# A change to a kernel

A Trainium2 kernel in raw Bass. Each change is traced through the code before it is run; then its result is given, and at the end why.

## The inputs

From the reference program:

~~~python
kernel_name = 'mk_xattn_ffn_d2_seqx_r4_28ab5e'
~~~

The reference program's inputs, by name, type and shape:

~~~text
x: float32 [4, 512, 256]
ctx_1024: float32 [4, 512, 256]
L0_xattn_Wq: float32 [256, 256]
L0_xattn_bq: float32 [256]
L0_xattn_Wk: float32 [256, 256]
L0_xattn_bk: float32 [256]
L0_xattn_Wv: float32 [256, 256]
L0_xattn_bv: float32 [256]
L0_xattn_Er: float32 [512, 16]
L0_ffn_ln1_w: float32 [256]
L0_ffn_ln1_b: float32 [256]
L0_ffn_ln2_w: float32 [256]
L0_ffn_ln2_b: float32 [256]
L0_ffn_Wqkv: float32 [256, 768]
L0_ffn_bqkv: float32 [768]
L0_ffn_Wo: float32 [256, 256]
L0_ffn_bo: float32 [256]
L0_ffn_gate_W: float32 [256, 8]
L0_ffn_fc1_w: float32 [8, 1024, 256]
L0_ffn_fc1_b: float32 [8, 1024]
L0_ffn_fc2_w: float32 [8, 256, 1024]
L0_ffn_fc2_b: float32 [8, 256]
L1_xattn_Wq: float32 [256, 16, 64]
L1_xattn_bq: float32 [16, 64]
L1_xattn_Wk: float32 [256, 16, 64]
L1_xattn_bk: float32 [16, 64]
L1_xattn_Wv: float32 [256, 16, 64]
L1_xattn_bv: float32 [16, 64]
L1_xattn_Wo: float32 [16, 64, 256]
L1_xattn_bo: float32 [256]
L1_ffn_router_w: float32 [16, 256]
L1_ffn_router_b: float32 [16]
L1_ffn_expert_w: float32 [16, 256, 256]
~~~

## The kernel

This version passes the check below. Parts that the changes do not touch are left out, as marked.

~~~python
from contextlib import ExitStack
import concourse.bass as bass
from concourse import mybir
ALU = mybir.AluOpType
ACT = mybir.ActivationFunctionType
AX = mybir.AxisListType
F32 = mybir.dt.float32
F32R = mybir.dt.float32r
BF16 = mybir.dt.bfloat16
I32 = mybir.dt.int32
P = 128
D = 256
DK = D // P
B, S = 4, 512
T = B * S
TB = T // P
RT = S // P
H0, DH0 = 16, 16
HG = P // DH0
HH = H0 // HG
IT = P // HG
VW0 = DH0 + 1
# ... lines 23 to 26 left out
HP = H1 // 2
# ... lines 28 to 33 left out
LOW = -3e38
NT0 = TOP0 * T // P + E0
NTAB = TB + E0 * E0 + NT0 + E0
ORDER = (1, 2, 3, 0)
UNITS = [(r, t, RT // (r + 1)) for r in ORDER for t in range(0, 8, RT // (r + 1))]
NU = len(UNITS)
ALL_UNITS = [(hh, *u) for hh in range(HH) for u in UNITS]
NUA = len(ALL_UNITS)
GROUPS = [(hh, r) for hh in range(HH) for r in ORDER]
NG = len(GROUPS)
LAST_UNIT = [max(i for i, (hh, r, _, _) in enumerate(ALL_UNITS) if (hh, r) == g) for g in GROUPS]
PV_AT = [[] for _ in range(NUA + 3)]
for _g in range(NG):
    _first = LAST_UNIT[_g] + 3
    _n = max(LAST_UNIT[_g + 1] - LAST_UNIT[_g] - 1, 2) if _g + 1 < NG else 1
    for _h in range(HG):
# ... lines 50 to 59 stand in the diff
def build(nc, A, out):
    with ExitStack() as ctx:
        sem = lambda name: ctx.enter_context(nc.semaphore(name))
        base = nc.sbuf_base + 31 & ~31
        at = [base]
# ... lines 65 to 69 left out
        def place(name, shape, dt, o=None):
            n = 1
            for s in shape[1:]:
                n *= s
            nbytes = n * (2 if dt == BF16 else 4)
            return nc.alloc_sbuf_tensor_at(name, shape, dt, offset=region(nbytes) if o is None else o)
        KB = 1024
        X = place("X", [P, TB, D], F32)
        rQB = region(32 * KB)
        rKT = region(16 * KB)
        rR1 = region(32 * KB)
        NT = place("NT", [P, DK, T], F32)
        rVE = region(TB * H0 * VW0 * 4)
        rPT = region(28 * KB)
        Pb = place("Pb", [P, 4, S], F32)
        rW0 = region(6 * KB)
        rWF = region(8 * KB)
        rQS = region(8 * KB)
        nrm = place("nrm", [P, 4, D], F32)
        KT = place("KT", [P, HH, T], F32, rKT)
        VE = place("VE", [P, TB, H0, VW0], F32, rVE)
        RB = place("RB", [P, HH, S // 8, 8, HG], F32, rR1)
        CT0 = place("CT0", [P, DK, T], F32, rR1)
        Hs = place("Hs", [P, TB, D], F32, rR1)
        ON = place("ON", [P, TB, D], F32, rR1 + 16 * KB)
        QB = place("QB", [P, HH, S, HG], F32, rQB)
# ... lines 96 to 103 stand in the diff
        sel_f = place("sel_f", [P, HG, P], F32, rQB)
        mask_f = place("mask_f", [P, 8, P], F32, rQB + 4 * KB)
        EW = place("EW", [P, E0, (DK * F0 + FK * D)], F32, rQB)
        assert rPT + 16 * KB >= rQB + E0 * 16 * KB
        NM = place("NM", [P, TB, D], F32, rPT + 16 * KB)
        zero = place("zero", [P, 8, D], F32, rWF)
# ... lines 110 to 143 left out
        rows1 = place("rows1", [P, H1 * DH1 + D], F32, rW0)
# ... lines 145 to 153 left out
        idf = place("idf", [P, P], F32)
# ... lines 155 to 158 left out
        cols = place("cols", [P, NCOLS], F32)
        rows0 = place("rows0", [P, 3, D], F32)
        st = place("st", [P, TB, 6], F32)
        mv = place("mv", [P, TB, 2], F32)
        sd = place("sd", [P, TB], F32)
# ... lines 164 to 169 stand in the diff
        lg2 = place("lg2", [P, TB, E1 + 8], F32)
        top = place("top", [P, TB, 8], F32)
        gat = place("gat", [P, TB, E1], F32)
        gA = place("gA", [P, TB], F32)
        gB = place("gB", [P, TB], F32)
        gC = place("gC", [P, TB], F32)
# ... lines 176 to 185 stand in the diff
        g_full = [sem(f"g_full{i}") for i in range(2)]
        g_free = [sem(f"g_free{i}") for i in range(2)]
        chain = sem("dve_chain")
        s_out = sem("s_out")
        KV1 = HP + 2 * RT
# ... lines 191 to 197 stand in the diff
            n_use += n
        def slot(name, j, b=0, per=0):
            u = USE[name] + j
            return u % 2, u // 2 + b * (per // 2)
        def kv1_use(b):
            return ("kv1", 0, 0, 0) if isinstance(b, int) and b == 0 else ("p1", HP, b - 1, PER1)
        def wo1_at(final):
            return HP if final else HP + KV1
        def bank_for_write(eng, name, j, b=0, per=0):
            i, k = slot(name, j, b, per)
            eng.wait_ge(g_free[i], k)
            return G[i]
        def wrote(ins, name, j):
            ins.then_inc(g_full[slot(name, j)[0]], 1)
        def bank_for_read(eng, name, j, b=0, per=0):
            i, k = slot(name, j, b, per)
            eng.wait_ge(g_full[i], k + 1)
            return G[i]
        def has_read(ins, name, j):
            ins.then_inc(g_free[slot(name, j)[0]], 1)
# ... lines 218 to 220 left out
        def wait_all_stored(eng, name):
            u = USE[name] + N_USE[name]
            for i in range(2):
                eng.wait_ge(g_free[i], (u + 1 - i) // 2)
# ... lines 225 to 227 left out
        ln_sem = {t: {k: sem(f"ln{t}_{k}") for k in ("var", "sd", "nrm")} for t in range(5)}
        ln_sem["h"] = {k: sem(f"lnh_{k}") for k in ("var", "sd", "nrm")}
        class AttnSems:
            def __init__(self, tag):
                self.sc = sem(tag + "_scores")
                self.nm = sem(tag + "_negmax")
                self.ex = sem(tag + "_exp")
                self.tr = sem(tag + "_transposed")
                self.pt = sem(tag + "_pt")
                self.pv = sem(tag + "_pv")
# ... lines 238 to 244 stand in the diff
        s_xb = sem("x_plus_bo1")
        s_gate = sem("gates")
        s_e = {k: sem("moe0_" + k) for k in
               ("y", "x",
                "xt", "xT",
# ... lines 250 to 254 left out
        s_zero = sem("zero")
        s_xz = sem("pair_tokens_zeroed")
        s_xs = sem("pair_tokens")
        s_xin = [sem(f"moe0_xin{i}") for i in range(2)]
        s_yst = [sem(f"moe0_stored{i}") for i in range(2)]
        s_yp = [sem(f"pair_outputs{i}") for i in range(4)]
        s_rt = {k: sem("router_" + k) for k in ("mask", "in0", "exp0", "in1", "exp1")}
        s_y1 = sem("moe1_y")
        s_m1 = sem("moe1_acc")
        s_khi = sem("a1_keys_high")
        s_q1 = sem("a1_queries_split")
        s_lo = sem("moe1_tokens_split")
        s_wh = sem("moe1_weights_high")
        s_ws = sem("moe1_weights_split")
        SUMS = [(0, 0)]
        for tb in range(1, TB):
# ... lines 271 to 274 left out
        def _(sp):
            sp.dma_start(CT0[:], A["ctxT"].rearrange("(k p) t -> p k t", p=P)).then_inc(ld["ctx0"], 16)
            for i, w in enumerate(("wq0T", "wk0T", "wv0T")):
                sp.dma_start(W0[:, i], A[w].rearrange("(k p) n -> p k n", p=P)).then_inc(ld["w0"], 16)
            for dst, src in ((cols[:], A["cols"]), (idf[:], A["ident"]), (hm4[:], A["hm4"]), (hm8[:], A["hm8"]),
                             (sel_f[:], A["sel"]), (mask_f[:], A["maskc"])):
                sp.dma_start(dst, src).then_inc(ld["const"], 16)
            for i, r in enumerate(("bv0", "bvf", "bof")):
                sp.dma_start(rows0[:, i], A[r].partition_broadcast(P)).then_inc(ld["const"], 16)
            sp.dma_start(X[:], A["x"].rearrange("(t p) d -> p t d", p=P)).then_inc(ld["x"], 16)
            sp.wait_ge(s_er0, 1)
            for g in range(HG):
                sp.dma_start(ErS[DH0 * g:DH0 * g + DH0, g:g + S], A["ErT"]).then_inc(ld["er"], 16)
            sp.wait_ge(s_zero, 1)
# ... lines 289 to 296 stand in the diff
            sp.dma_start(rb_row[:], A["rb"].partition_broadcast(P)).then_inc(ld["late"], 16)
            sp.dma_start(B1[:], A["fc1b"]).then_inc(ld["late"], 16)
            def expert_weights(e):
                sp.dma_start(EW[:, e, 0:DK * F0].rearrange("p (k f) -> p k f", k=DK),
# ... lines 301 to 312 stand in the diff
            sp.dma_start(rconst[:], A["rconst"]).then_inc(ld["route"], 16)
            sp.dma_start(rtab[:], A["rtab"]).then_inc(ld["route"], 16)
            sp.wait_ge(s_xh, TB)
            sp.wait_ge(ln_sem[2]["nrm"], TB)
            expert_weights(3)
# ... lines 318 to 341 left out
            def context(b):
                sp.dma_start(CTb[:], A["ctxT"].rearrange("(k p) t -> p k t", p=P)[:, :, bass.ds(b * S, S)])\
                    .then_inc(ld["ctx1"], 16)
            context(0)
            for i, w, name in ((1, "wk1", "w1kv"), (2, "wv1", "w1kv"), (0, "wq1", "w1")):
                sp.dma_start(W1[:, i], A[w].rearrange("(k p) n -> p k n", p=P)).then_inc(ld[name], 16)
            sp.wait_ge(s_yst[0], 16 * (NT0 // 2))
            sp.wait_ge(s_yst[1], 16 * (NT0 // 2))
            sp.dma_start(rows1[:, 0:H1 * DH1], A["bv1"].partition_broadcast(P)).then_inc(ld["rows1"], 16)
            sp.dma_start(rows1[:, H1 * DH1:], A["bo1"].partition_broadcast(P)).then_inc(ld["rows1"], 16)
            sp.dma_start(WO1[:], A["wo1"].rearrange("(k p) n -> p k n", p=P)).then_inc(ld["w1"], 16)
            wait_all_written(sp, "kv1", 0)
            context(1)
            with sp.Fori(1, B - 1) as b:
                wait_all_written(sp, "p1", HP, b - 1, PER1)
# ... lines 357 to 369 left out
        def _(pool):
            nc.gpsimd.memset(ErS[:], 0.0).then_inc(s_er0, 1)
            nc.gpsimd.memset(eps_c[:], LN_EPS).then_inc(s_eps, 1)
            nc.gpsimd.memset(zero[:], 0.0).then_inc(s_zero, 1)
            pool.wait_ge(ld["const"], 16 * 9)
# ... lines 375 to 380 stand in the diff
            pool.wait_ge(s_xz, 16 * (NT0 // 8))
            pool.wait_ge(s_e["idx"], 2)
            for tb in range(TB):
                for i in range(TOP0):
                    pool.indirect_dma_start(xs, bass.IndirectOffsetOnAxis(pos[i][:, tb:tb + 1], 0), NM[:, tb, :],
# ... lines 386 to 393 left out
            pool.wait_ge(ld["rows1"], 32)
            for tb in range(TB):
                pool.wait_ge(ln_sem[3]["nrm"], tb + 1)
                nc.gpsimd.tensor_tensor(X[:, tb], X[:, tb], rows1[:, H1 * DH1:], ALU.add).then_inc(s_xb, 1)
# ... lines 398 to 403 left out
        def _(pe):
            mm = nc.tensor.matmul
            def project(bank, w, src, n, m=P):
                for k in range(DK):
                    last = mm(bank[0:m, 0:n], w(k), src(k), start=(k == 0), stop=(k == DK - 1))
                return last
            def keys_values(name, wk, wv, src_k, src_v):
                for hh in range(HH):
                    for b in range(B):
                        j = hh * B + b
                        bank = bank_for_write(pe, name, j)
                        wrote(project(bank, lambda k: wk(k, hh), lambda k: src_k(k, b), S), name, j)
                for tb in range(TB):
                    j = 8 + tb
                    bank = bank_for_write(pe, name, j)
                    wrote(project(bank, lambda k: src_v(k, tb), wv, D), name, j)
# ... lines 420 to 426 left out
            def queries0(name, hh, b, w):
                per, j = HH * (1 + HG if name == "q0" else 1), hh * (1 + HG if name == "q0" else 1)
                bank = bank_for_write(pe, name, j, b, per)
                wrote(project(bank, lambda k: w(k, hh), lambda k: NT[:, k, bass.ds(b * S, S)], S), name, j)
# ... lines 431 to 447 left out
            def attention0(a, b, rel, last):
                def scores(n):
# ... lines 450 to 458 left out
                    for i in range(tiles):
                        t = 8 * r + t0 + i
                        o, w = i * P * (r + 1), IT * (t + 1)
                        mm(SC[n % 3][:, o + r * P:o + r * P + P], idb[:], maskb[:, t % 8, :], start=True, stop=False,
                           skip_group_check=True)
# ... lines 464 to 470 left out
                    ins.then_inc(a.sc, 1)
                def transposes(n):
                    _, r, _, tiles = ALL_UNITS[n]
                    pe.wait_ge(a.ex, b * NUA + n + 1)
                    if n >= 2:
                        pe.wait_ge(a.pt, b * NUA + n - 1)
# ... lines 477 to 482 left out
                def values(g, h):
                    hh, r = GROUPS[g]
                    if h == 0:
                        pe.wait_ge(a.pt, b * NUA + LAST_UNIT[g] + 1)
                        if g:
                            pe.wait_ge(a.mu, b * NG + g)
                    for c in range(r + 1):
                        lhsT = PT[r % 2][:, c].rearrange("p s (i h) -> p (s i) h", h=HG)[:, :, h]
                        rhs = VE[:, bass.ds(b * RT + c, 1), hh * HG + h, :]
                        ins = mm(OB[:, h * VW0:h * VW0 + VW0], lhsT, rhs,
                                 start=(c == 0), stop=(c == r), skip_group_check=True)
                    if h == HG - 1:
                        ins.then_inc(a.pv, 1)
                for n in range(NUA + 3):
                    if n < NUA:
                        prepare0(rel, b, n, last)
                        scores(n)
                    if 2 <= n < NUA + 2:
                        transposes(n - 2)
# ... lines 502 to 508 stand in the diff
                        lambda k, b: CT0[:, k, b * S:b * S + S], lambda k, tb: CT0[:, k, tb * P:tb * P + P])
            pe.wait_ge(ld["const"], 16 * 9)
            ln_transposes(0, "ln0", lambda tb: nrm[:, tb % 4])
            pe.wait_ge(ld["er"], 16 * HG)
            pe.wait_ge(s_init, 5)
            queries0("q0", 0, 0, WQ0)
            for h in range(HG):
                repeat0(0, 0, h)
            with pe.Fori(0, B - 1) as b:
                attention0(at0, b, True, False)
# ... lines 519 to 534 stand in the diff
            for tb in range(TB):
                bank = bank_for_write(pe, "wo", tb)
                wait_stored(pe, "ont", tb)
                wrote(project(bank, lambda k: NT[:, k, tb * P:tb * P + P], lambda k: WO[:, k, :], D), "wo", tb)
            ln_transposes(2, "ln2", lambda tb: NM[:, tb])
            pe.wait_ge(ld["late"], 80)
# ... lines 541 to 547 left out
            pe.wait_ge(ld["route"], 32)
            pe.wait_ge(s_rt["mask"], 1)
            bank = bank_for_write(pe, "rank", 0)
            mm(bank[:, 0:(TB + 1) * E0], rconst[:, 0:P], msk[:].rearrange("p t e -> p (t e)"), start=True, stop=False,
               skip_group_check=True)
# ... lines 553 to 619 left out
            def keys_values1(b):
                name, at, turn, per = kv1_use(b)
# ... lines 622 to 637 left out
            def attention1(b, final=False):
# ... lines 639 to 660 left out
                def values(g):
                    p, r = divmod(g, 4)
                    pe.wait_ge(at1.pt, b * 64 + 2 * g + 2)
                    if g:
                        pe.wait_ge(at1.mu, b * 32 + g)
                    for h in range(2):
                        for c in range(RT):
                            lhsT = PT1[g % 2][:, c].rearrange("p (i h) -> p i h", h=2)[:, :, h]
                            last = mm(OB[:, h * VW1:h * VW1 + VW1], lhsT, V1[:, c, 2 * p + h, :],
                                      start=(c == 0), stop=(c == RT - 1), skip_group_check=True)
                    last.then_inc(at1.pv, 1)
# ... lines 672 to 731 left out
        def _(act):
            af = nc.scalar.activation
            def ln_part(t, name, w=None, bcol=None, transposed=True, split=False):
                act.wait_ge(ln_sem[t]["var"], 1)
                af(sd[:], mv[:, :, 1], ACT.Sqrt, bias=eps_c[:, 0:1]).then_inc(ln_sem[t]["sd"], 1)
                for tb in range(TB if transposed else 0):
# ... lines 738 to 740 left out
                    for k in range(DK):
                        if w is None:
                            last = af(NT[:, k, tb * P:tb * P + P], bank[:, k * P:k * P + P], ACT.Identity)
                        else:
                            last = af(NT[:, k, tb * P:tb * P + P], bank[:, k * P:k * P + P], ACT.Identity,
                                      scale=cols[:, w + k:w + k + 1], bias=cols[:, bcol + k:bcol + k + 1])
                    has_read(last, name, tb)
            def keys(name, bcol):
                for hh in range(HH):
                    for b in range(B):
                        bank = bank_for_read(act, name, hh * B + b)
                        ins = af(KT[:, hh, b * S:b * S + S], bank[:], ACT.Identity,
                                 bias=cols[:, bcol + hh:bcol + hh + 1])
                        has_read(ins, name, hh * B + b)
# ... lines 755 to 760 left out
            def attention0(a, b, rel, last):
                for n in range(NUA + 2):
                    if n < NUA:
                        _, r, _, tiles = ALL_UNITS[n]
                        if rel and n == Q_AT:
                            high_parts(1, b)
                        if rel and n == NU + Q_AT and not last:
                            high_parts(0, b + 1)
                        act.wait_ge(a.nm, b * NUA + n + 1)
                        if n >= 4:
                            act.wait_ge(a.tr, b * NUA + n - 3)
                        w = P * (r + 1)
                        for i in range(tiles):
                            c = n % 4 * 4 + i
                            ins = af(Pb[:, n % 4, i * w:i * w + w], SC[n % 3][:, i * w:i * w + w], ACT.Exp,
                                     bias=nm[:, c:c + 1])
                        ins.then_inc(a.ex, 1)
                    if n >= 2:
                        m = n - 2
                        hh, r, t0, tiles = ALL_UNITS[m]
                        g = GROUPS.index((hh, r))
                        act.wait_ge(a.tr, b * NUA + m + 1)
                        if t0 == 0 and g >= 2:
                            act.wait_ge(a.pv, b * NG + g - 1)
                        af(PT[r % 2][:, 0:r + 1, t0:t0 + tiles, :].rearrange("p c t q -> p c (t q)"),
                           TR[m % 2][:, 0:(r + 1) * tiles * P].rearrange("p (c q) -> p c q", c=r + 1),
                           ACT.Copy).then_inc(a.pt, 1)
            act.wait_ge(ld["const"], 16 * 9)
            keys("kv0", COLS["bk0"])
            act.wait_ge(s_eps, 1)
            ln_part(0, "ln0")
            high_parts(0, 0)
            with act.Fori(0, B - 1) as b:
                attention0(at0, b, True, False)
# ... lines 795 to 804 stand in the diff
                            ACT.Copy), "ont", tb)
            ln_part(2, "ln2", COLS["ln2w"], COLS["ln2b"])
            act.wait_ge(s_rt["in0"], 1)
            af(lg2[:, :, 0:E0], lg2[:, :, 0:E0], ACT.Exp).then_inc(s_rt["exp0"], 1)
            for i in range(4):
# ... lines 810 to 812 left out
            def tokens(j):
                act.wait_ge(s_e["xt"], j + 1)
                for k in range(DK):
                    w, bcol = COLS["ln2w"] + k, COLS["ln2b"] + k
                    last = af(xT[:, k, :], PS[0][:, k * P:k * P + P], ACT.Identity, scale=cols[:, w:w + 1],
                              bias=cols[:, bcol:bcol + 1])
                last.then_inc(s_e["xT"], 1)
            def moe0_tile(j, s, last=False):
# ... lines 821 to 823 left out
                for f in range(FK):
                    if f % 4 == 0:
                        act.wait_ge(s_e["tr"], 2 * j + 1 + f // 4)
                    ins = af(hT[:, f, :], PS[3 + f // 4][:, f % 4 * P:f % 4 * P + P], ACT.Gelu,
                             bias=b1c[s][:, f:f + 1])
# ... lines 829 to 837 left out
            def keys1(b):
                name, at, turn, per = kv1_use(b)
                for m in range(HP):
                    bank = bank_for_read(act, name, at + m, turn, per)
                    af(K1hi[:, m, :], bank[:], ACT.Identity,
                       bias=cols[:, COLS["bk1"] + m:COLS["bk1"] + m + 1]).then_inc(s_khi, 1)
# ... lines 844 to 875 left out
            af(lg2[:, :, 0:E1], lg2[:, :, 0:E1], ACT.Exp).then_inc(s_rt["exp1"], 1)
        @block.vector
        def _(dve):
# ... lines 879 to 884 left out
            def ln_part(t, name, src, dst, ready=None, first=0):
# ... lines 886 to 892 left out
                last.then_inc(ln_sem[t]["var"], 1)
                dve.wait_ge(ln_sem[t]["sd"], 1)
                link(v.reciprocal(rstd[:], sd[:]))
                for tb in range(TB):
                    if name and tb >= 4:
                        i, k = slot(name, tb - 4)
# ... lines 899 to 910 stand in the diff
                                              cols[:, bcol:bcol + 1], mask[:].unsqueeze(1).to_broadcast([P, n, m]),
                                              ALU.add, ALU.mult)
            def spread0(name, bcol, hh, b, part, parts):
                per, j = HH * (1 + HG if name == "q0" else 1), hh * (1 + HG if name == "q0" else 1)
                bank = bank_for_read(dve, name, j, b, per)
                if name == "q0":
                    dve.wait_ge(s_qhi, b * HH + hh + 1)
                n = S // parts
                ins = spread(QB[:, hh, part * n:part * n + n], bank[:, part * n:part * n + n], bcol + hh, hm4)
                if name == "qf" and part == parts - 1:
                    has_read(ins, name, j)
# ... lines 922 to 951 left out
            def normalised(a, dst, heads, width, g, b, per):
                dve.wait_ge(a.pv, b * per + g + 1)
                if g:
                    dve.wait_ge(a.mu, b * per + g)
                o = OB[:, 0:heads * width].rearrange("p (h w) -> p h w", w=width)
                v.reciprocal(rec[:, 0:heads], o[:, :, width - 1]).then_inc(a.rc, 1)
                dve.wait_ge(a.rc, b * per + g + 1)
                v.tensor_tensor(dst.rearrange("p (h w) -> p h w", w=width - 1), o[:, :, 0:width - 1],
                                rec[:, 0:heads].unsqueeze(2).to_broadcast([P, heads, width - 1]), ALU.mult)\
                    .then_inc(a.mu, 1)
            def attention0(a, b, to_x, last):
                def output(g):
                    hh, r = GROUPS[g]
                    off = (b * RT + r) * D + hh * P
                    if to_x:
                        if g:
                            dve.wait_ge(a.o, b * NG + g)
                        normalised(a, tmp[:], HG, VW0, g, b, NG)
                        dve.wait_ge(a.mu, b * NG + g + 1)
                        x = X[:].rearrange("p t d -> p (t d)")[:, bass.ds(off, P)]
                        v.tensor_tensor(x, x, tmp[:], ALU.add).then_inc(a.o, 1)
                    else:
                        normalised(a, ON[:].rearrange("p t d -> p (t d)")[:, bass.ds(off, P)], HG, VW0, g, b, NG)
                for n in range(NUA):
                    _, r, _, tiles = ALL_UNITS[n]
                    negmax(a, b, n, NUA, tiles, P * (r + 1))
                    prepare0(to_x, b, n, last)
                    if n - 1 in PV_DONE:
                        output(PV_DONE.index(n - 1))
                for g in range(NG):
                    if PV_DONE[g] >= NUA - 1:
                        output(g)
                dve.wait_ge(a.o if to_x else a.mu, b * NG + NG)
            v.memset(VE[:, :, :, DH0:VW0], 1.0).then_inc(s_init, 1)
            v.memset(lg[:], LOW).then_inc(s_init, 1)
            dve.wait_ge(ld["const"], 16 * 9)
# ... lines 988 to 994 stand in the diff
            spread0("q0", COLS["bq0"], 0, 0, 0, 1)
            low_parts(0, 0)
            for h in range(HG):
                spread_repeated(0, 0, h)
            with dve.Fori(0, B - 1) as b:
                attention0(at0, b, True, False)
            attention0(at0, B - 1, True, True)
            dve.wait_ge(at0.o, NG * B)
# ... lines 1003 to 1013 stand in the diff
                has_read(v.tensor_tensor(Hs[:, tb], bank[:, 0:D], Hs[:, tb], ALU.add), "wo", tb)
            ln_part(2, None, lambda tb: Hs[:, tb], lambda tb: NM[:, tb],
                    ready=lambda tb: wait_stored(dve, "wo", tb))
            def top_mask(width, k):
# ... lines 1018 to 1044 left out
            v.tensor_tensor(gat[:, :, 0:E0], gat[:, :, 0:E0], over(gB[:], E0), ALU.mult).then_inc(s_gate, 1)
# ... lines 1046 to 1112 left out
            def keys_values1(b):
                name, at, turn, per = kv1_use(b)
# ... lines 1115 to 1117 left out
                    has_read(v.scalar_tensor_tensor(K1lo[:, m, :], bank[:], cols[:, COLS["bk1"] + m:COLS["bk1"] + m + 1],
                                                    K1hi[:].bitcast(F32)[:, m, :], ALU.add, ALU.subtract),
                             name, at + m)
# ... lines 1121 to 1137 left out
            def attention1(b, final=False):
                def queries(p, step):
                    bank = bank_for_read(dve, "p1", p, b, PER1)
                    bias = cols[:, COLS["bq1"] + p:COLS["bq1"] + p + 1]
# ... lines 1142 to 1153 left out
                    at = step % 2 * n
                    ins = v.tensor_tensor(out[:, at:at + n, :],
# ... lines 1156 to 1219 left out
            for tb in range(TB):
                v.tensor_scalar(X[:, tb], X[:, tb], gC[:, tb:tb + 1], None, ALU.add).then_inc(s_m1, 2)
            gat_flat = gat[:].rearrange("p t e -> p (t e)")
            def turn(eq, i, last=False):
                for tb, o in SUMS:
# ... lines 1225 to 1227 left out
                    else:
                        dve.wait_ge(s_m1, eq * (4 * TB) + (i + 1) * (2 * TB) + SUMS.index((tb, 0)) + 1)
                    v.scalar_tensor_tensor(X[:, tb], PS[tb % 8][:, o * D:o * D + D],
                                           gat_flat[:, bass.ds(4 * eq + 2 * i + tb * E1 + o, 1)], X[:, tb],
                                           ALU.mult, ALU.add).then_inc(s_m1, 1)
                    if (tb, o) == (2, 0) and not last:
                        split_weights(eq * 2 + i + 1, 1 - i)
            dve.wait_ge(ld["we"], 16 * DK)
# ... lines 1236 to 1239 left out
            turn(E1 // 4 - 1, 1, last=True)
def kernel(**inputs):
    import numpy as np
    import concourse.bacc as bacc
    from concourse.bass_utils import run_bass_kernel_spmd
# ... lines 1245 to 1253 stand in the diff
    for s in range(8):
        masks[:, s] = np.where(p[None, :] > IT * s + (p // HG)[:, None], f(-1e30), f(0))
    selm = np.zeros((P, HG, P), f)
    for h in range(HG):
        selm[:, h] = (p[:, None] // DH0 == h) & (p[:, None] % DH0 == p[None, :] % DH0)
    arrays = {
        "x": x["x"].reshape(T, D), "ctxT": x["ctx_1024"].reshape(T, D).T,
        "wq0T": x["L0_xattn_Wq"].T, "wk0T": x["L0_xattn_Wk"].T, "wv0T": x["L0_xattn_Wv"].T,
        "ErT": x["L0_xattn_Er"].T, "bv0": x["L0_xattn_bv"], "bvf": x["L0_ffn_bqkv"][2 * D:], "bof": x["L0_ffn_bo"],
        "cols": packed, "ident": np.eye(P, dtype=f),
# ... lines 1264 to 1270 stand in the diff
        "rtab": np.tile(np.concatenate([P * np.arange(TB), np.tri(E0).reshape(-1), np.arange(NT0), np.arange(E0)])
                        .astype(f), (P, 1)), "fc2b": x["L0_ffn_fc2_b"],
        "wq1": x["L1_xattn_Wq"].reshape(D, H1 * DH1), "wk1": x["L1_xattn_Wk"].reshape(D, H1 * DH1),
        "wv1": x["L1_xattn_Wv"].reshape(D, H1 * DH1), "wo1": x["L1_xattn_Wo"].reshape(H1 * DH1, D),
        "bv1": x["L1_xattn_bv"].reshape(-1), "bo1": x["L1_xattn_bo"],
# ... lines 1276 to 1278 left out
    given, A = {}, {}
    for name, a in arrays.items():
        a = np.ascontiguousarray(a)
        given[f"in_{name}"] = a
        A[name] = nc.dram_tensor(f"in_{name}", a.shape, mybir.dt.from_np(a.dtype), kind="ExternalInput").ap()
# ... lines 1284 to 1287 left out
~~~

## The check

Each version is built for the chip and then run in the instruction-level simulator with its race detector on. The run must end, and the outputs must be finite and agree with the reference within bounds. A version can fail by a data race, a semaphore race, a deadlock, NaN or inf, wrong values, a read of memory that it has not written, or a refusal by the build. The simulator fills memory that was never written with NaN and refuses most reads of bytes that still belong to an earlier tile.

## Change 1, to the kernel above

~~~diff
--- before.py
+++ after.py
@@ -50,10 +50,20 @@
         PV_AT[_first + _h * _n // HG].append((_g, _h))
 PV_DONE = [max(n for n, at in enumerate(PV_AT) if (g, HG - 1) in at) for g in range(NG)]
 Q_AT, SPREAD_AT, QLO_AT, SEL_AT = 0, (1, 3, 5, 7), 8, (9, 11, 12, 14, 15, 17, 18, 20)
+HQ = 4
+HGS = H0 // HQ
+NJ = B * HGS
+NSU = RT * HQ
+AHEAD = 4
+Q_STEP, OT_STEP, MX_STEP = 4, 8, 13
+M_USES = [("q", 0), ("q", 1), ("mx", 0)]
+for _n in range(NJ + 1):
+    M_USES += [("q", _n + 2)] * (_n + 2 < NJ) + [("ot", _n - 1)] * (_n >= 1) + [("mx", _n + 1)] * (_n + 1 < NJ)
+M_AT = {use: i for i, use in enumerate(M_USES)}
 COLS = {}
 _at = 0
-for _name, _n in [("bq0", 2), ("bk0", 2), ("ln1w", 2), ("ln1b", 2), ("ln2w", 2), ("ln2b", 2), ("bqkv", 6),
-                  ("bq1", HP), ("bk1", HP)]:
+for _name, _n in [("bq0", 2), ("bk0", 2), ("ln1w", 2), ("ln1b", 2), ("ln2w", 2), ("ln2b", 2), ("bqf", HGS),
+                  ("bkf", HGS), ("bq1", HP), ("bk1", HP)]:
     COLS[_name] = _at
     _at += _n
 NCOLS = _at
@@ -96,8 +106,17 @@
         PT = [place("PT0", [P, 3, 8, P], F32, rPT), place("PT1", [P, 4, 8, P], F32, rPT + 12 * KB)]
         ErS = place("ErS", [P, ERW], F32)
         W0 = place("W0", [P, 3, DK, D], F32, rW0)
-        WF = place("WF", [P, DK, 3 * D], F32, rWF)
-        WO = place("WO", [P, DK, D], F32, rWF + 6 * KB)
+        WFq = place("WFq", [P, DK, HGS * P], F32, rWF)
+        WFk = place("WFk", [P, DK, HGS * P], F32, rWF + 4 * KB)
+        WFv = place("WFv", [P, DK, D], F32, rQS)
+        WO = place("WO", [P, DK, D], F32, rQS + 2 * KB)
+        KP = place("KP", [P, HGS, T], F32, rQB)
+        QP = [place(f"QP{i}", [P, S], F32, rKT + 2 * KB * i) for i in range(3)]
+        MX = [place(f"MX{i}", [P, RT, P], F32, rKT + 6 * KB + 2 * KB * i) for i in range(2)]
+        OS = [place(f"OS{i}", [P, S], F32, rKT + 10 * KB + 2 * KB * i) for i in range(2)]
+        maskw = place("maskw", [P, S], F32, rKT + 14 * KB)
+        PTf = [place(f"PTf{i}", [P, HQ, S], F32, rPT + 8 * KB * i) for i in range(3)]
+        dump = [place(f"dump{i}", [P, S], F32, rPT + 24 * KB + 2 * KB * i) for i in range(2)]
         qhi = place("qhi", [P, S], F32R, rQS)
         qlo = place("qlo", [P, S], F32R, rQS + 2 * KB)
         sel = place("sel", [P, HG, P], F32R, rQS + 4 * KB)
@@ -164,6 +183,7 @@
         rstd = place("rstd", [P, TB], F32)
         nm = place("nm", [P, 16], F32)
         rec = place("rec", [P, 8], F32)
+        rec16 = place("rec16", [P, RT * HQ], F32)
         tmp = place("tmp", [P, P], F32)
         eps_c = place("eps_c", [P, 1], F32)
         lg = place("lg", [P, TB, E1 + 8], F32)
@@ -176,10 +196,12 @@
         gT = place("gT", [E0, TB, P], F32, rQS)
         PS = [ctx.enter_context(nc.psum_tensor(f"PS{i}", [P, 512], F32)) for i in range(8)]
         SC, TR, OB, G = PS[0:3], PS[3:5], PS[5], PS[6:8]
+        NAT, STB, OUT, MB = PS[0:3], PS[3:6], PS[6], PS[7]
+        HQ8 = P // HQ
         xs = nc.dram_tensor("pair_tokens", (NT0 * P, D), F32, kind="Internal").ap()
         ys = nc.dram_tensor("pair_outputs", (NT0 * P, D), F32, kind="Internal").ap()
         ld = {k: sem("ld_" + k) for k in
-              ("ctx0", "w0", "const", "x", "er", "wf", "late", "route", "ew", "w1kv", "w1", "ctx1", "rows1", "we0", "we")}
+              ("ctx0", "w0", "const", "x", "er", "wf", "wvo", "late", "route", "ew", "w1kv", "w1", "ctx1", "rows1", "we0", "we")}
         s_er0 = sem("s_er0")
         s_init = sem("s_init")
         s_eps = sem("s_eps")
@@ -191,7 +213,7 @@
         PER1 = HP + KV1 + 3 * RT
         USE, N_USE = {}, {}
         n_use = 0
-        for name, n in [("kv0", 24), ("ln0", TB), ("q0", B * 2 * (1 + HG)), ("ln1", TB), ("kvf", 24), ("qf", 2 * B),
+        for name, n in [("kv0", 24), ("ln0", TB), ("q0", B * 2 * (1 + HG)), ("ln1", TB), ("kvf", 2 * NJ),
                         ("ont", TB), ("wo", TB), ("ln2", TB), ("rt0", 1), ("rank", 1), ("gt", 4), ("kv1", KV1), ("ln3", TB),
                         ("p1", B * PER1 - KV1), ("ln4", TB), ("rt1", 1)]:
             USE[name], N_USE[name] = n_use, n
@@ -238,7 +260,18 @@
                 self.rc = sem(tag + "_recip")
                 self.mu = sem(tag + "_norm")
                 self.o = sem(tag + "_out")
-        at0, atf, at1 = AttnSems("a0"), AttnSems("af"), AttnSems("a1")
+        at0, at1 = AttnSems("a0"), AttnSems("a1")
+        f_nat = sem("f_scores")
+        f_max = sem("f_max")
+        f_st = sem("f_scores_transposed")
+        f_ex = sem("f_exp")
+        f_ca = sem("f_causal")
+        f_pv = sem("f_pv")
+        f_os = sem("f_out_copied")
+        f_rc = sem("f_recip")
+        f_mw = sem("f_bank_written")
+        f_mr = sem("f_bank_read")
+        f_mz = sem("f_max_zeroed")
         s_qhi = sem("qhi")
         s_hb = sem("hs_plus_bias")
         s_xh = sem("x_plus_hs")
@@ -289,8 +322,8 @@
             for i in range(NT0 // 8):
                 sp.dma_start(xs.rearrange("(t p) d -> p t d", p=P)[:, 8 * i:8 * i + 8], zero[:]).then_inc(s_xz, 16)
             sp.wait_ge(s_xz, 16 * (NT0 // 8))
-            sp.dma_start(WF[:], A["wqkv"].rearrange("(k p) n -> p k n", p=P)).then_inc(ld["wf"], 16)
-            sp.dma_start(WO[:], A["wo"].rearrange("(k p) n -> p k n", p=P)).then_inc(ld["wf"], 16)
+            sp.dma_start(WFk[:], A["wkf"].rearrange("(k p) n -> p k n", p=P)).then_inc(ld["wf"], 16)
+            sp.dma_start(WFq[:], A["wqf"].rearrange("(k p) n -> p k n", p=P)).then_inc(ld["wf"], 16)
             sp.dma_start(GW[:], A["gate_w"].rearrange("(k p) n -> p k n", p=P)).then_inc(ld["late"], 16)
             sp.dma_start(RW[:], A["rwT"].rearrange("(k p) n -> p k n", p=P)).then_inc(ld["late"], 16)
             sp.dma_start(fc2b[:], A["fc2b"]).then_inc(ld["late"], 16)
@@ -301,12 +334,18 @@
                              A["fc1T"][e].rearrange("(k p) f -> p k f", p=P)).then_inc(ld["ew"], 16)
                 sp.dma_start(EW[:, e, DK * F0:].rearrange("p (k d) -> p k d", k=FK),
                              A["fc2T"][e].rearrange("(k p) d -> p k d", p=P)).then_inc(ld["ew"], 16)
-            sp.wait_ge(atf.sc, B * NUA)
-            for e in (0, 1, 2):
+            sp.wait_ge(ln_sem["h"]["var"], 1)
+            sp.dma_start(WFv[:], A["wvf"].rearrange("(k p) n -> p k n", p=P)).then_inc(ld["wvo"], 16)
+            sp.dma_start(WO[:], A["wo"].rearrange("(k p) n -> p k n", p=P)).then_inc(ld["wvo"], 16)
+            sp.dma_start(maskw[:], A["maskw"]).then_inc(ld["wvo"], 16)
+            sp.wait_ge(f_st, NJ * NSU)
+            for e in (0, 1):
                 expert_weights(e)
-            sp.wait_ge(atf.pv, B * NG)
+            sp.wait_ge(f_pv, NJ * RT)
             for e in (6, 7):
                 expert_weights(e)
+            sp.wait_ge(f_mr, M_AT["ot", NJ - 1] + 1)
+            expert_weights(2)
             wait_all_stored(sp, "ont")
             expert_weights(4)
             wait_all_stored(sp, "wo")
@@ -375,6 +414,11 @@
             for tb in range(TB):
                 pool.wait_ge(ln_sem[1]["nrm"], tb + 1)
                 nc.gpsimd.tensor_tensor(Hs[:, tb], Hs[:, tb], rows0[:, 2], ALU.add).then_inc(s_hb, 1)
+            for k in range(NJ * RT):
+                pool.wait_ge(f_ex, HQ * (k + 1))
+                diag = PTf[k % 3][:, :, 0:P]
+                nc.gpsimd.affine_select(diag, diag, [[0, HQ], [1, P]], ALU.is_ge, 0.0, base=0, channel_multiplier=-1)\
+                    .then_inc(f_ca, 1)
             for tb in range(TB):
                 wait_stored(pool, "wo", tb)
                 nc.gpsimd.tensor_tensor(X[:, tb], X[:, tb], Hs[:, tb], ALU.add).then_inc(s_xh, 1)
@@ -502,7 +546,6 @@
                     for g, h in PV_AT[n]:
                         values(g, h)
             WQ0 = lambda k, hh: W0[:, 0, k, hh * P:hh * P + P]
-            WQF = lambda k, hh: WF[:, k, hh * P:hh * P + P]
             pe.wait_ge(ld["ctx0"], 16)
             pe.wait_ge(ld["w0"], 48)
             keys_values("kv0", lambda k, hh: W0[:, 1, k, hh * P:hh * P + P], lambda k: W0[:, 2, k, :],
@@ -519,16 +562,94 @@
             attention0(at0, B - 1, True, True)
             ln_transposes(1, "ln1", lambda tb: nrm[:, tb % 4])
             pe.wait_ge(ld["wf"], 32)
+            pe.wait_ge(ld["wvo"], 48)
             wait_all_stored(pe, "ln1")
-            keys_values("kvf", lambda k, hh: WF[:, k, D + hh * P:D + hh * P + P], lambda k: WF[:, k, 2 * D:3 * D],
-                        lambda k, b: NT[:, k, b * S:b * S + S], lambda k, tb: NT[:, k, tb * P:tb * P + P])
-            queries0("qf", 0, 0, WQF)
-            with pe.Fori(0, B - 1) as b:
-                attention0(atf, b, False, False)
-            attention0(atf, B - 1, False, True)
+            for n in range(NJ):
+                b, g = divmod(n, HGS)
+                bank = bank_for_write(pe, "kvf", n)
+                wrote(project(bank, lambda k: WFk[:, k, g * P:g * P + P],
+                              lambda k: NT[:, k, b * S:b * S + S], S), "kvf", n)
+            for tb in range(TB):
+                bank = bank_for_write(pe, "kvf", NJ + tb)
+                wrote(project(bank, lambda k: NT[:, k, tb * P:tb * P + P], lambda k: WFv[:, k, :], D), "kvf", NJ + tb)
+            wait_all_stored(pe, "kvf")
+            def scores_f(g):
+                n, u = divmod(g, NSU)
+                r, j = u // HQ, (u + 2) % HQ
+                if u == 0:
+                    pe.wait_ge(f_mr, M_AT["q", n] + 1)
+                if g >= 3:
+                    pe.wait_ge(f_max, g - 2)
+                b, hg = divmod(n, HGS)
+                w, o = P * (r + 1), HQ8 * j
+                mm(NAT[g % 3][:, 0:w], QP[n % 3][o:o + DH0, r * P:r * P + P],
+                   KP[o:o + DH0, hg, b * S:b * S + w], start=True, stop=True).then_inc(f_nat, 1)
+            def scores_t(s):
+                n, u = divmod(s, NSU)
+                c, j = divmod(u, HQ)
+                if u == 0:
+                    pe.wait_ge(f_mr, M_AT["mx", n] + 1)
+                if s >= 3:
+                    pe.wait_ge(f_ex, s - 2)
+                b, hg = divmod(n, HGS)
+                o = HQ8 * j
+                mm(STB[s % 3][:, 0:S - c * P], KP[o:o + DH0 + 1, hg, b * S + c * P:b * S + c * P + P],
+                   QP[n % 3][o:o + DH0 + 1, c * P:S], start=True, stop=True).then_inc(f_st, 1)
+            def values_f(n, c):
+                pe.wait_ge(f_ca, n * RT + c + 1)
+                if c == 0 and n:
+                    pe.wait_ge(f_os, n)
+                b, hg = divmod(n, HGS)
+                for j in range(HQ):
+                    last = mm(OUT[HQ8 * j:HQ8 * j + VW0, c * P:S], VE[:, b * RT + c, hg * HQ + j, :],
+                              PTf[(n * RT + c) % 3][:, j, 0:S - c * P], start=(c == 0), stop=(c == RT - 1),
+                              skip_group_check=True)
+                last.then_inc(f_pv, 1)
+            def queries_f(n):
+                m = M_AT["q", n]
+                b, hg = divmod(n, HGS)
+                if m:
+                    pe.wait_ge(f_mr, m)
+                project(MB, lambda k: WFq[:, k, hg * P:hg * P + P], lambda k: NT[:, k, b * S:b * S + S], S)\
+                    .then_inc(f_mw, 1)
+            def max_to_rows(n):
+                pe.wait_ge(f_mr, M_AT["mx", n])
+                pe.wait_ge(f_max, n * NSU + NSU)
+                for r in range(RT):
+                    last = nc.tensor.transpose(MB[:, r * P:r * P + P], MX[n % 2][:, r, :], idf[:])
+                last.then_inc(f_mw, 1)
+            def out_to_tokens(n):
+                pe.wait_ge(f_mr, M_AT["ot", n])
+                pe.wait_ge(f_os, n + 1)
+                for r in range(RT):
+                    last = nc.tensor.transpose(MB[:, r * P:r * P + P], OS[n % 2][:, r * P:r * P + P], idf[:])
+                last.then_inc(f_mw, 1)
+            pe.wait_ge(f_mz, 1)
+            queries_f(0)
+            queries_f(1)
+            for g in range(NSU + AHEAD):
+                scores_f(g)
+            max_to_rows(0)
+            for n in range(NJ + 1):
+                for u in range(NSU):
+                    g, s = (n + 1) * NSU + AHEAD + u, n * NSU + u
+                    if g < NJ * NSU:
+                        scores_f(g)
+                    if n < NJ:
+                        scores_t(s)
+                    if u == 3 and n:
+                        values_f(n - 1, RT - 1)
+                    if n < NJ and u in (7, 11, 15):
+                        values_f(n, u // HQ - 1)
+                    if u == Q_STEP and n + 2 < NJ:
+                        queries_f(n + 2)
+                    if u == OT_STEP and n:
+                        out_to_tokens(n - 1)
+                    if u == MX_STEP and n + 1 < NJ:
+                        max_to_rows(n + 1)
             for tb in range(TB):
                 bank = bank_for_write(pe, "ont", tb)
-                pe.wait_ge(atf.mu, NG * (tb // RT) + RT + ORDER.index(tb % RT) + 1)
+                pe.wait_ge(f_mr, M_AT["ot", NJ - 1] + 1)
                 for k in range(DK):
                     last = nc.tensor.transpose(bank[:, k * P:k * P + P], ON[:, tb, k * P:k * P + P], idf[:])
                 wrote(last, "ont", tb)
@@ -795,10 +916,42 @@
             attention0(at0, B - 1, True, True)
             ln_part("h", None, transposed=False)
             ln_part(1, "ln1", COLS["ln1w"], COLS["ln1b"])
-            keys("kvf", COLS["bqkv"] + 2)
-            with act.Fori(0, B - 1) as b:
-                attention0(atf, b, False, False)
-            attention0(atf, B - 1, False, True)
+            for n in range(NJ):
+                b, g = divmod(n, HGS)
+                bank = bank_for_read(act, "kvf", n)
+                has_read(af(KP[:, g, b * S:b * S + S], bank[:], ACT.Identity,
+                            bias=cols[:, COLS["bkf"] + g:COLS["bkf"] + g + 1]), "kvf", n)
+            def queries_f(n):
+                act.wait_ge(f_mw, M_AT["q", n] + 1)
+                if n >= 3:
+                    act.wait_ge(f_st, (n - 2) * NSU)
+                c = COLS["bqf"] + n % HGS
+                af(QP[n % 3][:], MB[:], ACT.Identity, bias=cols[:, c:c + 1]).then_inc(f_mr, 1)
+            def exp_f(s):
+                n, u = divmod(s, NSU)
+                c, j = divmod(u, HQ)
+                k = n * RT + c
+                act.wait_ge(f_st, s + 1)
+                if j == 0 and k >= 3:
+                    act.wait_ge(f_pv, k - 2)
+                w = S - c * P
+                af(PTf[k % 3][:, j, 0:w], STB[s % 3][:, 0:w], ACT.Exp, scale=DH0 ** -0.5).then_inc(f_ex, 1)
+            def copy_out(n):
+                act.wait_ge(f_pv, n * RT + RT)
+                if n >= 2:
+                    act.wait_ge(f_mw, M_AT["ot", n - 2] + 1)
+                af(OS[n % 2][:], OUT[:], ACT.Copy).then_inc(f_os, 1)
+            wait_all_stored(act, "kvf")
+            queries_f(0)
+            queries_f(1)
+            for n in range(NJ + 1):
+                for u in range(NSU):
+                    if n < NJ:
+                        exp_f(n * NSU + u)
+                    if u == Q_STEP + 1 and n + 2 < NJ:
+                        queries_f(n + 2)
+                    if u == 5 and n:
+                        copy_out(n - 1)
             for tb in range(TB):
                 bank = bank_for_read(act, "ont", tb)
                 has_read(af(NT[:, :, tb * P:tb * P + P], bank[:, 0:D].rearrange("p (k q) -> p k q", k=DK),
@@ -899,12 +1052,12 @@
                         dve.wait_ge(g_full[i], k + 1)
                     v.tensor_scalar(dst(tb), src(tb), mv[:, tb, 0:1], rstd[:, tb:tb + 1], ALU.subtract, ALU.mult)\
                         .then_inc(ln_sem[t]["nrm"], 1)
-            def values(name, row):
+            def values(name, row, at):
                 for tb in range(TB):
-                    bank = bank_for_read(dve, name, 8 + tb)
+                    bank = bank_for_read(dve, name, at + tb)
                     has_read(v.tensor_tensor(VE[:, tb, :, 0:DH0], bank[:, 0:D].rearrange("p (h d) -> p h d", d=DH0),
                                              rows0[:, row].rearrange("p (h d) -> p h d", d=DH0), ALU.add),
-                             name, 8 + tb)
+                             name, at + tb)
             def spread(out, bank, bcol, mask):
                 n, m = out.shape[1], out.shape[2]
                 return v.scalar_tensor_tensor(out, bank.unsqueeze(2).to_broadcast([P, n, m]),
@@ -988,7 +1141,7 @@
             v.tensor_copy(idb[:], idf[:]).then_inc(s_init, 1)
             v.tensor_copy(maskb[:], mask_f[:]).then_inc(s_init, 1)
             v.tensor_copy(sel[:], sel_f[:]).then_inc(s_init, 1)
-            values("kv0", 0)
+            values("kv0", 0, 8)
             dve.wait_ge(ld["x"], 16)
             dve.wait_ge(s_init, 5)
             ln_part(0, "ln0", lambda tb: X[:, tb], lambda tb: nrm[:, tb % 4])
@@ -1003,11 +1156,48 @@
             ln_part("h", None, lambda tb: X[:, tb], lambda tb: Hs[:, tb])
             dve.wait_ge(ln_sem["h"]["nrm"], TB)
             ln_part(1, "ln1", lambda tb: Hs[:, tb], lambda tb: nrm[:, tb % 4])
-            values("kvf", 1)
-            spread0("qf", COLS["bqkv"], 0, 0, 0, 1)
-            with dve.Fori(0, B - 1) as b:
-                attention0(atf, b, False, False)
-            attention0(atf, B - 1, False, True)
+            values("kvf", 1, NJ)
+            for i in range(2):
+                last = v.memset(MX[i][:], 0.0)
+            last.then_inc(f_mz, 1)
+            dve.wait_ge(f_mz, 1)
+            dve.wait_ge(ld["wvo"], 48)
+            def row_max(g):
+                n, u = divmod(g, NSU)
+                r, j = u // HQ, (u + 2) % HQ
+                w = P * (r + 1)
+                if u == 0 and n >= 2:
+                    dve.wait_ge(f_mw, M_AT["mx", n - 2] + 1)
+                dve.wait_ge(f_nat, g + 1)
+                if g >= 2:
+                    dve.wait_ge(f_max, g - 1)
+                v.tensor_tensor_reduce(dump[g % 2][:, 0:w], NAT[g % 3][:, 0:w], maskw[:, S - w:S], 1.0, LOW, ALU.add, ALU.max,
+                                       MX[n % 2][:, r, HQ8 * j + DH0:HQ8 * j + DH0 + 1]).then_inc(f_max, 1)
+            def queries_with_max(n):
+                dve.wait_ge(f_mw, M_AT["mx", n] + 1)
+                v.tensor_tensor(QP[n % 3][:], MB[:], QP[n % 3][:], ALU.add).then_inc(f_mr, 1)
+            def outputs_f(n):
+                b, hg = divmod(n, HGS)
+                dve.wait_ge(f_mw, M_AT["ot", n] + 1)
+                o = MB[:].rearrange("p (r j w) -> p r j w", r=RT, w=HQ8)
+                rc = rec16[:].rearrange("p (r j) -> p r j", r=RT)
+                v.reciprocal(rc, o[:, :, :, DH0]).then_inc(f_rc, 1)
+                dve.wait_ge(f_rc, n + 1)
+                on = ON[:, b * RT:b * RT + RT, hg * HQ * DH0:(hg + 1) * HQ * DH0].rearrange("p r (j d) -> p r j d", d=DH0)
+                v.tensor_tensor(on, o[:, :, :, 0:DH0], rc.unsqueeze(3).to_broadcast([P, RT, HQ, DH0]), ALU.mult)\
+                    .then_inc(f_mr, 1)
+            for g in range(NSU + AHEAD):
+                row_max(g)
+            queries_with_max(0)
+            for n in range(NJ + 1):
+                for u in range(NSU):
+                    g = (n + 1) * NSU + AHEAD + u
+                    if g < NJ * NSU:
+                        row_max(g)
+                    if u == OT_STEP and n:
+                        outputs_f(n - 1)
+                    if u == MX_STEP and n + 1 < NJ:
+                        queries_with_max(n + 1)
             for tb in range(TB):
                 bank = bank_for_read(dve, "wo", tb)
                 dve.wait_ge(s_hb, tb + 1)
@@ -1245,9 +1435,16 @@
     x = {k: np.asarray(a) for k, a in inputs.items()}
     f = np.float32
     col = lambda a, n: a.reshape(n, P).T
+    def heads(a, extra):
+        a = a.reshape(*a.shape[:-1], H0, DH0)
+        o = np.zeros((*a.shape[:-2], H0, P // HQ), f)
+        o[..., 0:DH0] = a
+        o[..., DH0] = extra
+        return o.reshape(*a.shape[:-2], H0 * P // HQ)
     packed = np.concatenate([
         col(x["L0_xattn_bq"], 2), col(x["L0_xattn_bk"], 2), col(x["L0_ffn_ln1_w"], 2), col(x["L0_ffn_ln1_b"], 2),
-        col(x["L0_ffn_ln2_w"], 2), col(x["L0_ffn_ln2_b"], 2), col(x["L0_ffn_bqkv"], 6),
+        col(x["L0_ffn_ln2_w"], 2), col(x["L0_ffn_ln2_b"], 2),
+        col(heads(x["L0_ffn_bqkv"][:D], 0.0), HGS), col(heads(x["L0_ffn_bqkv"][D:2 * D], -1.0), HGS),
         col(x["L1_xattn_bq"], HP), col(x["L1_xattn_bk"], HP)], axis=1)
     p = np.arange(P)
     masks = np.zeros((P, 8, P), f)
@@ -1264,7 +1461,9 @@
         "hm4": np.where(p[:, None] // DH0 == np.arange(HG)[None, :], f(DH0 ** -0.5), f(0)),
         "hm8": np.where(p[:, None] // DH1 == np.arange(2)[None, :], f(DH1 ** -0.5), f(0)),
         "sel": selm, "maskc": masks,
-        "wqkv": x["L0_ffn_Wqkv"], "wo": x["L0_ffn_Wo"], "gate_w": x["L0_ffn_gate_W"],
+        "wqf": heads(x["L0_ffn_Wqkv"][:, :D], 0.0), "wkf": heads(x["L0_ffn_Wqkv"][:, D:2 * D], 0.0),
+        "wvf": x["L0_ffn_Wqkv"][:, 2 * D:], "maskw": np.where(np.arange(S)[None, :] - (S - P) > p[:, None], f(-1e30), f(0)),
+        "wo": x["L0_ffn_Wo"], "gate_w": x["L0_ffn_gate_W"],
         "fc1T": x["L0_ffn_fc1_w"].transpose(0, 2, 1), "fc2T": x["L0_ffn_fc2_w"].transpose(0, 2, 1),
         "fc1b": x["L0_ffn_fc1_b"].reshape(E0, FK, P).transpose(2, 1, 0),
         "rconst": np.concatenate([p[:, None] < p[None, :], np.ones((P, P), bool)], axis=1).astype(f),
~~~

### Trace

1. Hunks in order.
- Constants: HQ=4, HGS=4, NJ=16, NSU=16, M_USES/M_AT; COLS loses bqkv and gains bqf, bkf (4 each).
- Aliases: WFq/WFk in rWF; WFv/WO in rQS; KP in rQB; QP, MX, OS, maskw in rKT; PTf, dump in rPT; new rec16.
- PSUM: NAT=PS0-2, STB=PS3-5, OUT=PS6, MB=PS7. ld "wvo"; USE has kvf=32 and no qf; atf is replaced by f_* semaphores.
- sp: weight loads move, expert loads are gated on f_st, f_pv, f_mr.
- pool: affine_select on PTf. PE, ACT, DVE: the second attention is rewritten per job n. Host: padded heads, maskw.

2. Do the aliases fit? KP is 4*2048*4 = 32 KB, exactly rQB. rKT holds QP 6, MX 4, OS 4, maskw 2 = 16 KB. rPT holds PTf 24 and dump 4 = 28 KB. rWF holds 4+4, and rQS uses 2+2 of 8. New real space is rec16 (64 bytes) and two columns. So small a growth likely fits; no total is taken.

3. Is each alias free when written? `sp.wait_ge(ln_sem["h"]["var"], 1)` follows `dve.wait_ge(at0.o, NG * B)` on DVE, so all attention-0 values are done, and with them the reads of KT, qhi, qlo and sel on PE. WFv, WO and maskw may land. WFk/WFq replace zero, after the s_xz wait. KP replaces QB: ACT writes it after a kvf bank filled by PE, which is later in PE's order than every QB read, and matmuls complete in order. MX memsets follow `values("kvf", 1, NJ)`, whose g_full waits are later than every KT read. QP writes follow `wait_all_stored(act, "kvf")`.

4. Slot counts: the old kvf 24 + qf 8 = 32; the new 2*16 = 32. Later USE numbers stay the same. Values use j = NJ+tb on both PE and DVE.

5. Single bank MB has readers on two engines that both raise f_mr. Could a wait be met by the wrong increment? M_USES begins q0=0, q1=1, mx0=2; then for n=0: q2=3, mx1=4; n=1: q3=5, ot0=6, mx2=7. PE issues at u=4, 8, 13 in that order. `queries_f` waits f_mr >= m, the other two wait f_mr >= M_AT[use]. So write i starts only after read i-1, and a reader waits f_mw i+1. Increments are strictly chained; no ambiguity. The first write, with m=0, follows `wait_all_stored(pe, "kvf")`, which frees PS6 and PS7.

6. Deadlock on the first trip? PE: q0, q1, scores 0..19, each waiting f_max >= g-2; DVE runs row_max 0..19 and then queries_with_max(0), while PE reaches max_to_rows(0) with f_max >= 16. In loop n=0, scores_t(0) needs f_mr >= 3, given by that DVE add. u=4: queries_f(2); ACT reads it at u=5 after exp(5), which needs only scores_t(5). scores_t(8) needs f_ex 6, met before that ACT read. u=7: values_f(0,0) needs f_ca 1, so exps 0..3. u=12: scores_f(32) starts job 2 and needs q2 read, done at ACT u=5. u=13: max_to_rows(1) needs f_max 32, row_max(31) at u=11. No cycle.

7. Middle trip, n=1. exp k=4 needs f_pv 2 (u=11 of n=0); k=5 needs 3 (u=15); k=6 at u=8 needs 4, from values_f(0,3) at u=3. copy_out(0) at ACT u=5 needs f_pv 4. values_f(1,0) at u=7 waits f_os >= 1, freeing OUT. out_to_tokens(0) at u=8 waits f_mr 6, which is q3 read by ACT at u=5, before copy_out in ACT order. DVE's outputs_f(0) comes after row_max(44), whose score is issued first in PE step u=8. These progress. Last trip n=16: only values_f(15,3), copy_out(15), out_to_tokens(15) and outputs_f(15) remain, in matching order.

8. Buffer reuse. QP[n%3] is rewritten after f_st >= (n-2)*16, so job n-3 is done. The in-place max add touches rows that scores_f reads, but it waits f_mw of mx n, which PE raises after all 16 scores_f of that job. MX reuse waits f_mw of mx n-2; OS reuse waits f_mw of ot n-2; dump waits f_max g-1; rec16 is ordered through f_rc and then f_mr, PE, f_mw. PTf[k%3] waits f_pv k-2, and PE had waited f_ca, so the pool write is covered.

9. Does `af(OS[n % 2][:], OUT[:], ACT.Copy)` read unwritten PSUM? values_f fills partitions 32j..32j+16 only; rows 17..31 of each quadrant are left. PS6 was filled over 128 partitions by 512 columns by kvf key projections (both slots alternate), so stale but finite data is there. The transposes put them in columns 17..31 of each head, and outputs_f reads 0..16. Harmless.

10. Accumulation: for j, c=0 starts over columns 0..511 of quadrant j, clearing only that bank and quadrant per the Trainium skill's PSUM page. c=1..3 add on columns c*128 on. The four heads are in separate quadrants with full K, so there is no row-tile clash. scores_f and scores_t use row tiles 32*j but in separate banks, and each bank's rewrite waits for its reader. Starts 0/32/64/96 are the ones the TensorE page lists; K is 16 or 17.

11. Values. KP row 32j+16 has zero weight and bias -1; QP's is 0 plus max. So scores_t gives q.k - max, and exp scales by 0.25. maskw[:, S-w:S] puts -1e30 at col > p in the last 128 columns, the diagonal block. affine_select keeps q - p >= 0 with key on partitions: correct. Could exp of a future key overflow before the select? It needs a raw gap above 352; unlikely with normalised inputs. VE column 16 is ones, so `o[:, :, :, DH0]` is the sum. ON channel hg*64+j*16 matches head hg*4+j. heads() on a bias gives 512 values, four columns.

12. Operands: row_max has one PSUM input and one SBUF input; queries_with_max the same; outputs_f has rec16 in SBUF. Pool touches SBUF only. The argument order of tensor_tensor_reduce cannot be checked from the printed lines, and the Trainium skill does not say.

13. Experts, 16 KB each: 0 and 1 on KP after the last f_st, whose scores_f are earlier in PE order; 6 and 7 on VE and PTf0/PTf1 after f_pv 64; 2 on rKT after the last f_mr, when OS, MX, maskw and QP reads are done. NM covers PTf2 and dump only at ln2. gT covers WFv/WO after the wo matmuls. Left-out lines may count ld["ew"] or name COLS["bqkv"] or atf; that cannot be seen.

14. Weighing: no fault was reached. The riskiest new access is the in-place add to QP after PE's `scores_f` reads, closed by `dve.wait_ge(f_mw, M_AT["mx", n] + 1)`. What is left is the reduce's signature and unseen references. The forecast is that it passes.

Verdict before the run: it passes the check (chance of passing: 77 in 100).

### Result

The version passed the check.

## Why change 1 passed

A near version deadlocked:

~~~text
DeadlockException: Deadlock detected!
simulate(): machine quiescent with 20 timeline(s) still parked — deadlock:
  core 0 I-10999: parked on SemWait { wait: SyncWait { sync_type: semaphore, id: 163, ant_name: Some("f_scores_transposed"), wait_mode: sem_ge_imm, wait_value: Some(31), wait_reg: None }, receive_overhead_ns: 8 }
  core 0 I-14379: parked on SemWait { wait: SyncWait { sync_type: semaphore, id: 170, ant_name: Some("f_bank_written"), wait_mode: sem_ge_imm, wait_value: Some(8), wait_reg: None }, receive_overhead_ns: 7 }
[cut]
~~~

From that version to this one:

~~~diff
--- before.py
+++ after.py
@@ -270,5 +270,4 @@
         f_os = sem("f_out_copied")
         f_rc = sem("f_recip")
-        f_on = sem("f_out")
         f_mw = sem("f_bank_written")
         f_mr = sem("f_bank_read")
@@ -346,5 +345,5 @@
             for e in (6, 7):
                 expert_weights(e)
-            sp.wait_ge(f_on, NJ)
+            sp.wait_ge(f_mr, M_AT["ot", NJ - 1] + 1)
             expert_weights(2)
             wait_all_stored(sp, "ont")
@@ -651,5 +650,5 @@
             for tb in range(TB):
                 bank = bank_for_write(pe, "ont", tb)
-                pe.wait_ge(f_on, NJ)
+                pe.wait_ge(f_mr, M_AT["ot", NJ - 1] + 1)
                 for k in range(DK):
                     last = nc.tensor.transpose(bank[:, k * P:k * P + P], ON[:, tb, k * P:k * P + P], idf[:])
@@ -1187,5 +1186,5 @@
                 on = ON[:, b * RT:b * RT + RT, hg * HQ * DH0:(hg + 1) * HQ * DH0].rearrange("p r (j d) -> p r j d", d=DH0)
                 v.tensor_tensor(on, o[:, :, :, 0:DH0], rc.unsqueeze(3).to_broadcast([P, RT, HQ, DH0]), ALU.mult)\
-                    .then_inc(f_on, 1)
+                    .then_inc(f_mr, 1)
             for g in range(NSU + AHEAD):
                 row_max(g)
~~~

The easiest place to break is MB, one PSUM bank passed between PE and two readers by counts in `f_mr`. `M_AT` numbers every use, the "ot" ones included, so each wait assumes one `f_mr` increment per use. For the "ot" uses the line that supplies it is `ALU.mult)` followed by `.then_inc(f_mr, 1)` in `outputs_f`.

The order is q0=0, q1=1, mx0=2, q2=3, mx1=4, q3=5, ot0=6, mx2=7. In the near version that multiply raised `f_on`, so after ot0 `f_mr` stays at 6. At n=1, u=13, `max_to_rows(2)` waits for `f_mr` 7, so PE stops.

The message fits. By then PE has issued `scores_t(29)`, so `f_st` ends at 30 while ACT's `exp_f(30)` waits for 31. `queries_with_max(2)` waits for `f_mw` 8, which the stopped transpose would have supplied. The PE wait itself is cut from the message; it is derived from the code.

With `f_mr` restored the chain is unbroken to 48, the value that `M_AT["ot", NJ - 1] + 1` asks for. The deciding rule is the code's own counting.

On a chip. No chip run of this version is shown, and a pass in the simulator leaves that open.

The trace in hindsight. Step 5 decided it: its indices, with ot0=6 and mx2=7, recount correctly, and its chain is the one the near version broke. It never quoted the `outputs_f` increment on which the chain rests.



Step 14 put the greatest risk at the in-place add to QP; the near run shows the `f_mr` count failing.

The pass settles, for the simulator, step 12's doubt about `tensor_tensor_reduce` and step 13's about unseen `atf`, `bqkv` and `ld["ew"]` uses. Step 13's gT order rested on left-out lines. Step 11's "unlikely" was a guess that these inputs bore out.

To carry over. When several engines read one PSUM bank and waits use a position in a list of uses, check that every listed use has one increment of that same semaphore, and run the count through the first use of each kind.
